# Four-layer DiT stack of self-attention, cross-attention and MLP blocks

A Trainium2 kernel in raw Bass, and a series of changes to it. Each change is traced through the code, then its result is given.

The kernel sends 16 sequences of 256 tokens through the four entries of `LAYERS`, two sequences at a time in two slots, with a hardware loop of `ITERS` = 2 trips per layer and four rounds unrolled in each trip. `chain` lists the steps of one slot, `schedule` merges the two slots' chains into one list, and `Plan` numbers the uses of shared buffers along that list: the PSUM tensors `gen`, `score` and `pv`, and the ring of probabilities. The tensor engine fills PSUM, the scalar and vector engines empty it, GpSimd computes reciprocal roots and adds biases, and the sync engine issues the loads and stores. Semaphores such as `gen_full`, `gen_moved`, `xhat_ready` and `pv_moved` order the engines, and `Counts.val` turns a planned use into the value to wait for. Before the loops, `prepare` zeroes one slot's stacks on the vector engine and the other's on GpSimd, and `init_done` holds the tensor and scalar engines until both are ready.

## The inputs

The reference program's inputs, by name, type and shape:

~~~text
x: float32 [16, 256, 256]
cond_1024: float32 [16, 256]
ctx_1024: float32 [16, 77, 256]
mask_BxS2_bf1: bool [16, 77]
mask_SxS_bk0: bool [256, 256]
L0_xcond_adaLN_W: float32 [256, 2304]
L0_xcond_adaLN_b: float32 [2304]
L0_xcond_norm1_w: float32 [256]
L0_xcond_qkv_W: float32 [256, 768]
L0_xcond_attn_out_W: float32 [256, 256]
L0_xcond_normc_w: float32 [256]
L0_xcond_cq_W: float32 [256, 256]
L0_xcond_ck_W: float32 [256, 256]
L0_xcond_cv_W: float32 [256, 256]
L0_xcond_co_W: float32 [256, 256]
L0_xcond_norm2_w: float32 [256]
L0_xcond_mlp_W1: float32 [256, 1024]
L0_xcond_mlp_b1: float32 [1024]
L0_xcond_mlp_W2: float32 [1024, 256]
L0_xcond_mlp_b2: float32 [256]
L1_xcond_Wq: float32 [256, 256]
L1_xcond_bq: float32 [256]
L1_xcond_Wkv: float32 [256, 512]
L1_xcond_bkv: float32 [512]
L1_xcond_Wp: float32 [256, 256]
L1_xcond_bp: float32 [256]
L1_xcond_Wss_q: float32 [256, 512]
L1_xcond_bss_q: float32 [512]
L1_xcond_Wss_kv: float32 [256, 512]
L1_xcond_bss_kv: float32 [512]
L2_xcond_W_mod: float32 [256, 1536]
L2_xcond_b_mod: float32 [1536]
L2_xcond_W_qkv: float32 [256, 768]
L2_xcond_b_qkv: float32 [768]
L2_xcond_W_proj: float32 [256, 256]
L2_xcond_b_proj: float32 [256]
L2_xcond_W_qc: float32 [256, 256]
L2_xcond_b_qc: float32 [256]
L2_xcond_W_kvc: float32 [256, 512]
L2_xcond_b_kvc: float32 [512]
L2_xcond_W_cproj: float32 [256, 256]
L2_xcond_b_cproj: float32 [256]
L2_xcond_W_mlp1: float32 [256, 1024]
L2_xcond_b_mlp1: float32 [1024]
L2_xcond_W_mlp2: float32 [1024, 256]
L2_xcond_b_mlp2: float32 [256]
L3_xcond_ln1_w: float32 [512, 256]
L3_xcond_ln1_b: float32 [512]
L3_xcond_ln2_w: float32 [512, 256]
L3_xcond_ln2_b: float32 [512]
L3_xcond_ln3_w: float32 [512, 256]
L3_xcond_ln3_b: float32 [512]
L3_xcond_qkv_w: float32 [768, 256]
L3_xcond_sa_out_w: float32 [256, 256]
L3_xcond_q_w: float32 [256, 256]
L3_xcond_k_w: float32 [256, 256]
L3_xcond_v_w: float32 [256, 256]
L3_xcond_ca_out_w: float32 [256, 256]
L3_xcond_ffn_w1: float32 [1024, 256]
L3_xcond_ffn_b1: float32 [1024]
L3_xcond_ffn_w2: float32 [256, 1024]
L3_xcond_ffn_b2: float32 [256]
~~~

## The kernel

This version passes the check below. Parts that the changes do not touch are left out, as marked.

~~~python
from contextlib import ExitStack
import concourse.bass as bass
from concourse import mybir
F32 = mybir.dt.float32
F32R = mybir.dt.float32r
BF16 = mybir.dt.bfloat16
U8 = mybir.dt.uint8
ALU = mybir.AluOpType
ACT = mybir.ActivationFunctionType
AX_X = mybir.AxisListType.X
P = 128
B, S, D = 16, 256, 256
H, HD = 16, 16
CTX = 77
CTXP = CTX + 1
FF = 4 * D
TC = S // P
FC = D // P
FFC = FF // P
PAIRS = H // 2
SLOTS = 2
ROUNDS = B // SLOTS
PER_LOOP = 4
ITERS = ROUNDS // PER_LOOP
SCALE = HD ** -0.5
MASKED = 2.0 ** 120
VW = 32
HG = P // VW
NG = H // HG
HALVES = 2
class Block:
    def __init__(self, kind, mod=None, rope=False, mask=False, gate=None, qkv_bias=False, out_bias=False,
                 ctx=None, ctx_mod=None, gelu=None):
        self.kind, self.mod, self.rope, self.mask, self.gate = kind, mod, rope, mask, gate
        self.qkv_bias, self.out_bias, self.ctx, self.ctx_mod, self.gelu = qkv_bias, out_bias, ctx, ctx_mod, gelu
class Layer:
    def __init__(self, name, eps, rope_period, mod0, mods, gate0, gates, blocks):
        self.name, self.eps, self.rope_period, self.blocks = name, eps, rope_period, blocks
        self.mod0, self.mods, self.gate0, self.gates = mod0, mods, gate0, gates
        self.nb = len(blocks)
        self.all = blocks * PER_LOOP
        self.attn = [k for k, b in enumerate(self.all) if b.kind != "mlp"]
LAYERS = [
    Layer("L0", 1e-5, P, 0, 3, 0, 3, [
        Block("self", mod=0, rope=True, mask=True, gate=0),
        Block("cross", mod=1, gate=1, mask=True, ctx="raw"),
        Block("mlp", mod=2, gate=2, out_bias=True, gelu="tanh")]),
    Layer("L1", 1e-5, None, 3, 2, None, 0, [
        Block("cross", mod=0, qkv_bias=True, out_bias=True, ctx="norm", ctx_mod=1)]),
    Layer("L2", 1e-6, None, 5, 2, 3, 2, [
        Block("self", mod=0, qkv_bias=True, out_bias=True, gate=0),
        Block("cross", qkv_bias=True, out_bias=True, ctx="norm"),
        Block("mlp", mod=1, gate=1, out_bias=True, gelu="tanh")]),
    Layer("L3", 1e-5, S, 7, 3, None, 0, [
        Block("self", mod=0, rope=True),
        Block("cross", mod=1, rope=True, ctx="raw"),
        Block("mlp", mod=2, out_bias=True, gelu="erf")]),
]
N_MOD = 10
N_GATE = 5
def score_uses(blk):
    return PAIRS if blk.kind == "self" else PAIRS // 2
LAG = 0.0
def block_parts(layer, k):
    blk = layer.all[k]
    entry = [("cp", 0)] if k % layer.nb == 0 else []
    entry += [("ln", 0), ("nx", 0), ("xT", 0)]
    if blk.kind == "mlp":
        return [], entry, [("up", 0), ("up", 1), ("xb", 0)] + [("up", j) for j in range(2, FFC // 2)], [("down", c) for c in range(TC)]
    n = score_uses(blk) // HALVES
    if blk.kind == "cross":
        context = [("cn", 0), ("cT", 0), ("qkv", 1)] + [("stkK", j) for j in range(2)]
        middle = [("qkv", 0), ("stkQ", 0), ("stkQ", 1), ("S", 0), ("S", 1), ("stkQ", 2), ("stkQ", 3), ("mx", 0)]
        middle += [("S", 2), ("maxT", 0), ("S", 3), ("mx", 1), ("ST", 0), ("maxT", 1), ("ST", 1)]
    else:
        context = []
        middle = [("qkv", 0), ("qkv", 1)] + [(name, j) for j in range(2) for name in ("stkQ", "stkK")]
        middle += [("S", 0), ("S", 1), ("qkv", 2), ("stkQ", 2), ("stkK", 2), ("S", 2), ("S", 3), ("mx", 0), ("stkQ", 3), ("stkK", 3)]
        middle += [("S", 4), ("maxT", 0), ("S", 5), ("ST", 0), ("S", 6), ("ST", 1), ("S", 7), ("mx", 1), ("ST", 2), ("maxT", 1), ("ST", 3)]
    if blk.out_bias:
        middle.insert(middle.index(("S", 0)), ("xb", 0))
    if blk.kind == "cross":
        middle += [("W", 0), ("ST", 2), ("W", 1), ("pv", 0), ("ST", 3), ("W", 2), ("oX", 0), ("W", 3)]
    else:
        middle += [("W", 0), ("ST", 4), ("ST", 5), ("W", 1), ("pv", 0), ("ST", 6), ("oX", 0), ("W", 2), ("ST", 7), ("atT", 0), ("W", 3)]
    return context, entry, middle, [("pv", 1), ("oX", 1), ("atT", 1), ("out", 0)]
def chain(layer):
    parts = [[[(k, *step) for step in part] for part in block_parts(layer, k)] for k in range(len(layer.all))]
    out, entered = [], set()
    for k, (context, entry, middle, last) in enumerate(parts):
        blk = layer.all[k]
        if k not in entered:
            out += entry[:-1] + context + entry[-1:]
        elif blk.kind != "cross":
            pass
        else:
            out += entry
        out += middle
        if k + 1 < len(parts) and blk.kind == "mlp":
            out += parts[k + 1][1]
            entered.add(k + 1)
        if blk.kind == "self":
            norm, products, stacks = parts[k + 1][0][:2], parts[k + 1][0][2:3], parts[k + 1][0][3:]
            out[-1:-1] = norm
            out += last[:2] + products + last[2:] + stacks
            entered.add(k + 1)
        else:
            out += last
    return out
def needs(layer, k, name, j):
    blk = layer.all[k]
    n = score_uses(blk) // HALVES if blk.kind != "mlp" else 0
    entry = (k, "xT", 0)
    if name == "ln":
        return [] if k % layer.nb == 0 else [(k - 1, "out", 0)]
    if name == "qkv":
        return [(k, "cT", 0)] if blk.kind == "cross" and j == 1 else [entry]
    if name == "ST":
        return [(k, "maxT", j // n)]
    if name == "W":
        return [(k, "ST", group_fills(blk, j)[-1])] + ([(k, "pv", j // 2 - 1)] if j == 2 else [])
    if name == "S":
        return [(k, "stkQ", j // 2 if blk.kind == "self" else j), (k, "stkK", j // 2)]
    return {"nx": [(k, "ln", 0)], "xT": [(k, "nx", 0)], "cT": [(k, "cn", 0)], "up": [entry], "down": [(k, "up", FFC // 2 - 1)],
            "stkQ": [(k, "qkv", 1 if blk.kind == "self" else 0)], "stkK": [(k, "qkv", 1)],
            "mx": [(k, "S", (j + 1) * n - 1)], "maxT": [(k, "mx", j)],
            "pv": [(k, "W", 2 * j + 1)], "oX": [(k, "pv", j)], "atT": [(k, "oX", j)], "out": [(k, "atT", 1)]}.get(name, [])
def weights(layer, k, name, j):
    blk = layer.all[k]
    whole = blk.kind == "self"
    mask = 0.5 if blk.mask else 0.0
    if name == "qkv":
        if whole and j == 2:
            return [("pe", 1.8), ("dve", 0.8) if blk.qkv_bias else ("act", 1.0)]
        return [("pe", 1.8), ("dve", 2.9 if blk.rope else 2.0 if blk.qkv_bias or not whole else 1.6)]
    return {"cp": [("act", 0.2)], "ln": [("dve", 1.2), ("pool", 0.7)], "nx": [("dve", 0.7)],
            "xT": [("pe", 0.5), ("act", 0.6 if blk.mod is None else 1.0)],
            "cn": [("dve", 1.8 if blk.ctx == "norm" else 0.0)], "cT": [("pe", 0.2), ("act", 0.3)],
            "stkQ": [("pe", 0.5), ("act", 0.5)], "stkK": [("pe", 0.5), ("act", 1.0)] if whole else [("pe", 0.3), ("act", 0.7)],
            "S": [("pe", 0.5 + mask), ("dve", 1.2)] if whole else [("pe", 0.4 + mask / 2), ("dve", 0.8)], "mx": [("dve", 0.4)],
            "maxT": [("pe", 0.3), ("dve", 1.0)], "ST": [("pe", 0.5 + mask * whole), ("act", 1.0)], "W": [("pe", 1.1 if whole else 0.6)],
            "pv": [("act", 0.6)], "oX": [("pe", 0.5), ("dve", 0.7)], "atT": [("pe", 0.3), ("act", 0.4)] if whole else [("pe", 0.5), ("act", 0.6)],
            "out": [("pe", 1.8), ("dve", 0.7 if blk.gate is None else 1.3)], "xb": [("pool", 2.0)],
            "up": [("pe", 1.8), ("act", 0.8)], "down": [("pe", 3.5), ("dve", 0.4 if blk.gate is None else 0.7)]}[name]
HOP = 0.25
PATIENCE = 0.15
TABLE = 1.3
KEEP = 4.0
GEN = 3
def schedule(layer):
    left = [chain(layer) for _ in range(SLOTS)]
    free = {}
    end = {}
    rings = {"gen": [], "score": []}
    table = None
    owner = None
    order = []
    while any(left):
        best = None
        for s in range(SLOTS):
            if not left[s]:
                continue
            k, name, j = left[s][0]
            if name == "ST" and owner not in (None, s):
                continue
            t = max([LAG * s] + [end[(s, *need)] + HOP for need in needs(layer, k, name, j)])
            ring = "gen" if name in GEN_STEPS else "score" if name in ("S", "ST") else None
            depth = GEN if ring == "gen" else 2
            if ring and len(rings[ring]) >= depth:
                t = max(t, rings[ring][-depth] + HOP)
            shares = weights(layer, k, name, j)
            begin = max(t, free.get(shares[0][0], 0.0))
            changes = name in ("ST", "up") and table not in (None, name)
            rank = begin + PATIENCE * shares[0][1] + KEEP * changes
            if best is None or rank < best[0]:
                best = (rank, begin, s, shares, ring, changes)
        _, begin, s, shares, ring, changes = best
        k, name, j = left[s].pop(0)
        t = begin
        for engine, share in shares:
            t = max(t, free.get(engine, 0.0)) + share + (TABLE if changes and engine == "act" else 0.0)
            free[engine] = t
            t += HOP
        end[(s, k, name, j)] = t - HOP
        if ring:
            rings[ring].append(t - HOP)
        table = name if name in ("ST", "up") else table
        owner = s if name == "ST" else None if (name, j) == ("pv", 1) else owner
        order.append((k, s, name, j))
    return order
def head_group(blk, u):
    return u // 2 if blk.kind == "self" else u
def group_complete(blk, u):
    return blk.kind == "cross" or u % 2 == 1
def chunks_of(blk, h):
    return [h] if blk.kind == "self" else list(range(FC))
def group_fills(blk, g):
    return (2 * g, 2 * g + 1) if blk.kind == "self" else (g,)
FROM_ONE = ("gen0", "gen1", "gen2", "max0", "max1", "exp0", "exp1", "weighed", "pv", "split")
GEN_STEPS = ("xT", "cT", "qkv", "stkQ", "stkK", "maxT", "oX", "atT", "out", "up", "down")
PROBS = 4
class Plan:
    def __init__(self, layer):
        self.layer, self.steps = layer, schedule(layer)
        self.gen = {}
        self.score = {}
        self.probs = {}
        self.weighed = {}
        self.pv = {}
        n_gen = sum(step[2] in GEN_STEPS for step in self.steps)
        depth = GEN if n_gen % GEN == 0 else GEN - 1
        n_gen, users, done = 0, [], {(q, b): 0 for q in ("S", "ST") for b in range(2)}
        fills, reader = [], {}
        for step in self.steps:
            k, s, name, j = step
            if name in GEN_STEPS:
                self.gen[step] = (n_gen % depth, n_gen // depth)
                n_gen += 1
            if name in ("S", "ST"):
                b = len(users) % 2
                before = users[-2] if len(users) > 1 else "ST"
                self.score[step] = (b, done["S", b], done["ST", b], before)
                done[name, b] += 1
                users.append(name)
            if name == "ST":
                n = len(fills)
                self.probs[step] = (n % PROBS, reader[fills[n - PROBS]] + 1 if n >= PROBS else 0)
                fills.append(step)
            if name == "W":
                for u in group_fills(layer.all[k], j):
                    reader[(k, s, "ST", u)] = len(self.weighed)
                self.weighed[step] = len(self.weighed)
                if j == 0:
                    self.pv[(k, s)] = len(self.pv)
        assert n_gen % depth == 0 and len(users) % 2 == 0 and len(fills) % PROBS == 0 and users[-2:] == ["ST", "ST"]
        links = sum(links_of(layer, b) for b in layer.all) * SLOTS
        self.count = {**{f"gen{b}": n_gen // depth if b < depth else 0 for b in range(GEN)}, "max0": done["S", 0], "max1": done["S", 1], "exp0": done["ST", 0], "exp1": done["ST", 1],
                      "score": len(users) // 2, "weighed": len(self.weighed), "pv": HALVES * len(self.pv), "link": links, "block": len(layer.all),
                      "attn": len(layer.attn), "half": HALVES * len(layer.attn), "rows": 2 * HALVES * len(layer.attn), "split": 2 * len(layer.attn), "cnorm": sum(b.ctx == "norm" for b in layer.all),
                      "copies": COPIES[layer.name] * PER_LOOP, "gated": sum(b.gate is not None and b.out_bias for b in layer.all),
                      "biased": sum(b.out_bias for b in layer.all)}
COPIES = {"L0": 3, "L1": 1, "L2": 1, "L3": 1}
# ... lines 243 to 255 left out
def dit_stack(nc, a):
# ... lines 257 to 263 left out
    with keep:
        def sb(name, shape, dt=F32, stack=keep):
            return stack.enter_context(nc.sbuf_tensor(name, shape, dt))
        def sem(name):
            return keep.enter_context(nc.semaphore(name))
        score = [keep.enter_context(nc.psum_tensor(f"score{b}", [P, 2, 512], F32)) for b in range(2)]
        pv = keep.enter_context(nc.psum_tensor("pv", [P, NG // HALVES, S], F32))
        gen = [keep.enter_context(nc.psum_tensor(f"gen{b}", [P, 512], F32)) for b in range(GEN)]
# ... lines 272 to 282 left out
        gates_dram = nc.dram_tensor("gates_scratch", (B, N_GATE * D), F32, kind="Internal").ap()
        x_dram = nc.dram_tensor("x_scratch", (B, S, D), F32, kind="Internal").ap()
# ... lines 285 to 293 left out
        with ExitStack() as pro:
# ... lines 295 to 326 left out
            with nc.Block() as block:
                @block.sync
                def _(sp):
                    for dst, src in const_loads:
                        sp.dma_start(dst, src).then_inc(const_loaded, 16)
                    for key, name in ada_loads:
                        sp.dma_start(ada[key][:, :, :], a[name].rearrange("(c p) n -> p c n", p=P)).then_inc(adaln_loaded, 16)
                    sp.wait_ge(gates_ready, 3)
                    sp.dma_start(gates_dram, gates[:, :]).then_inc(gates_stored, 16)
                    sp.wait_ge(gates_stored, 16)
                @block.scalar
                def _(act):
                    act.wait_ge(const_loaded, 16 * len(const_loads))
                    act.activation(expT[:, :, :], condT[:, :, :], ACT.Exp, scale=-1.0).then_inc(silu_exp_done, 1)
                @block.vector
                def _(dve):
                    links = [0]
                    def link(ins):
                        links[0] += 1
                        ins.then_inc(pro_link, 1)
                        dve.wait_ge(pro_link, links[0])
                    dve.memset(ones_bf[:, :], 1.0)
                    dve.memset(minus_half[:, :], -0.5)
                    dve.memset(ones16[:, :], 1.0)
                    dve.wait_ge(const_loaded, 16 * len(const_loads))
                    dve.wait_ge(silu_exp_done, 1)
                    link(dve.tensor_scalar(expT[:, :, :], expT[:, :, :], 1.0, None, ALU.add))
# ... lines 354 to 378 left out
                def _(pe):
                    pe.wait_ge(const_loaded, 16 * len(const_loads))
                    pe.wait_ge(adaln_loaded, 16 * len(ada_loads))
                    pe.wait_ge(cond_ready, 1)
                    half = N_MOD * 2 * FC // 2
# ... lines 384 to 408 left out
        def per_slot(name, shape, dt=F32):
            return [sb(f"{name}{s}", shape, dt) for s in range(SLOTS)]
# ... lines 411 to 493 left out
        def weight_dmas(li, kind):
            out = []
            for key, names in weight_loads[li].items():
                if block_of[key] == kind:
                    width = w[key].shape[2] // len(names)
                    for i, name in enumerate(names):
                        out.append((w[key][:, :, i * width:(i + 1) * width], a[name].rearrange("(c p) n -> p c n", p=P)))
            for key, name in bias_loads[li].items():
                if block_of[key] == kind:
                    out.append((b1[:, :], a[name]) if key == "b1" else (bias[key][:, :], a[name].partition_broadcast(P)))
            return out
        loads_through = {kind: [16 * sum(len(weight_dmas(j, kind)) for j in range(li + 1)) for li in range(len(LAYERS))]
                         for kind in kinds}
        class Counts:
            def __init__(self, li, it):
                self.li, self.it, self.layer, self.plan = li, it, LAYERS[li], plans[li]
            def val(self, what, n):
                start = 1 if what in FROM_ONE else 0
                return self.it * self.plan.count[what] + (base[self.li][what] + n + start)
            def loads(self, k):
                return self.it * (16 * PER_LOOP) + 16 * (self.li * ROUNDS + k // self.layer.nb + 1)
            def copies(self, k):
                return self.val("copies", COPIES[self.layer.name] * (k // self.layer.nb + 1))
            def batch(self, k, s):
                return self.it * (PER_LOOP * SLOTS) + ((k // self.layer.nb) * SLOTS + s)
            def first(self, k):
                return k % self.layer.nb == 0
            def cnorm(self, k):
                return sum(b.ctx == "norm" for b in self.layer.all[0:k + 1])
            def biased(self, k):
                return sum(b.out_bias for b in self.layer.all[0:k + 1])
            def wait_normed(self, eng, k, s):
                eng.wait_ge(xhat_ready[s], self.val("block", k + 1))
            def attn(self, k):
                return self.layer.attn.index(k)
            def wait_moved(self, eng, step):
                b, n = self.plan.gen[step]
                eng.wait_ge(gen_moved[b], self.val(f"gen{b}", n + 1))
            def wait_filled(self, eng, step):
                b, n = self.plan.gen[step]
                eng.wait_ge(gen_full[b], self.val(f"gen{b}", n + 1))
                return gen[b], gen_moved[b]
            def wait_scores(self, eng, step):
                b, n_max, n_exp, _ = self.plan.score[step]
                eng.wait_ge(score_full[b], self.val("score", n_max + n_exp + 1))
                return b
        def gates_through(counts, k):
            before = sum(layer.gates > 0 for layer in LAYERS[0:counts.li])
            return counts.it * (16 * PER_LOOP) + 16 * (before * ROUNDS + k // counts.layer.nb + 1)
        def stored_before(counts, k):
            return counts.it * (16 * PER_LOOP) + 16 * (counts.li * ROUNDS + k // counts.layer.nb + 1)
        def prepare(eng, s):
            parts = qk_tok[s][:, :, :, :, :, :].bitcast(F32)
            for c in range(TC):
                eng.memset(parts[:, c, :, :, 0, :], 0.0)
            eng.memset(k_stack[s][:, :, :, :].bitcast(F32), 0.0)
            eng.memset(max_tok[s][:, :, :].bitcast(F32), 0.0)
            eng.memset(krow[s][:, :, :], 0.0)
            eng.memset(v_one[s][:, :, :, :], 0.0).then_inc(init_zeroed[s], 1)
            eng.wait_ge(init_zeroed[s], 1)
            eng.memset(v_one[s][:, :, :, HD:HD + 1], 1.0)
            for p in range(PAIRS):
                for part in range(2):
                    ins = eng.memset(parts[:, :, 1, 2 * p:2 * p + 2, 0, part * PAIRS + p], 1.0)
            ins.then_inc(init_done, 1)
        def max_rows(s, h, t):
            rows, pairs = slice(64 * t, 64 * t + 2 * PAIRS), PAIRS // HALVES
            return (q_stack[s][rows, h * pairs:(h + 1) * pairs, :],
                    maxT[s][rows, :].bitcast(F32).unsqueeze(1).to_broadcast([2 * PAIRS, pairs, S]))
        with nc.Block() as block:
            @block.sync
            def _(sp):
                def load_kind(li, kind):
                    if not weight_dmas(li, kind):
                        return
                    before = [j for j in range(li) if weight_dmas(j, kind)]
                    if before:
                        j = before[-1]
                        k = [b.kind for b in LAYERS[j].blocks].index(kind)
                        for s in range(SLOTS):
                            sp.wait_ge(x_ready[s], base[j]["block"] + (ROUNDS - 1) * LAYERS[j].nb + k + 1)
                    for dst, src in weight_dmas(li, kind):
                        sp.dma_start(dst, src).then_inc(w_loaded[kind], 16)
                def load_x(li, s, seq):
                    src = a["x"] if li == 0 else x_dram
                    sp.dma_start(x_in[s][:, :, :], src[seq].rearrange("(c p) d -> p c d", p=P)).then_inc(x_loaded[s], 16)
                def load_ctx(s, seq):
                    sp.dma_start(ctx_in[s][:, :], a["ctx"][seq]).then_inc(ctx_loaded[s], 16)
                def load_gate(layer, s, seq):
                    src = gates_dram[seq, layer.gate0 * D:(layer.gate0 + layer.gates) * D].partition_broadcast(P)
                    sp.dma_start(gate[s][:, 0:layer.gates, :].rearrange("p g d -> p (g d)"), src).then_inc(gate_loaded[s], 16)
                def store_x(li, s, seq):
                    dst = a["out"] if li == len(LAYERS) - 1 else x_dram
                    sp.dma_start(dst[seq].rearrange("(c p) d -> p c d", p=P), x[s][:, :, :]).then_inc(x_stored[s], 16)
                blocks_before = [0]
# ... lines 589 to 641 left out
                for s in range(SLOTS):
                    sp.wait_ge(x_stored[s], 16 * (len(LAYERS) * ROUNDS + 1))
            @block.tensor
            def _(pe):
                pe.wait_ge(init_done, SLOTS)
                def fill(counts, step):
                    b, n = counts.plan.gen[step]
                    pe.wait_ge(gen_moved[b], counts.val(f"gen{b}", n))
                    return gen[b], gen_full[b]
                def fill_scores(counts, step):
                    b, n_max, n_exp, before = counts.plan.score[step]
                    if before == "S":
                        pe.wait_ge(max_done[b], counts.val(f"max{b}", n_max))
                    else:
                        pe.wait_ge(exp_done[b], counts.val(f"exp{b}", n_exp))
                    return score[b], score_full[b]
                def project(out, xT, weight, cols):
                    for fc in range(FC):
                        mm = pe.matmul(out, xT[:, fc], weight[:, fc, cols], start=fc == 0, stop=fc == FC - 1)
                    return mm
                def transpose_tokens(counts, step, src):
                    buf, full = fill(counts, step)
                    for fc in range(FC):
                        for c in range(TC):
                            mm = pe.transpose(buf[:, fc * S + c * P:fc * S + c * P + P], src[:, c, fc * P:fc * P + P], ident[:, :])
                    mm.then_inc(full, 1)
                def transpose_ctx(counts, k, s, blk):
                    if blk.ctx == "norm":
                        pe.wait_ge(chat_ready[s], counts.val("cnorm", counts.cnorm(k)))
                        src = chat[s]
                    else:
                        pe.wait_ge(ctx_loaded[s], counts.loads(k))
                        src = ctx_in[s]
                    buf, full = fill(counts, (k, s, "cT", 0))
                    for fc in range(FC):
                        mm = pe.transpose(buf[:, fc * P:fc * P + CTX], src[:, fc * P:fc * P + P], ident[0:CTX, 0:CTX])
                    mm.then_inc(full, 1)
                def project_in(counts, k, s, blk, j):
                    context = blk.kind == "cross" and j == 1
                    counts.wait_moved(pe, (k, s, "cT" if context else "xT", 0))
                    pe.wait_ge(w_loaded[blk.kind], loads_through[blk.kind][counts.li])
                    buf, full = fill(counts, (k, s, "qkv", j))
# ... lines 684 to 747 left out
                def weigh(counts, k, s, blk, g):
# ... lines 749 to 755 left out
                    if within == 0:
                        pe.wait_ge(pv_moved, counts.val("pv", HALVES * counts.plan.pv[(k, s)] + half))
                    for kc in range(chunks):
                        for i in range(HG):
# ... lines 760 to 765 left out
                def transpose_back(counts, k, s, h):
                    pe.wait_ge(pv_moved, counts.val("pv", HALVES * counts.plan.pv[(k, s)] + h + 1))
                    buf, full = fill(counts, (k, s, "oX", h))
                    per_half = NG // HALVES
                    for c in range(TC):
                        for i in range(per_half):
                            at_col = (c * per_half + i) * P
                            mm = pe.transpose(buf[:, at_col:at_col + P], oT[s][:, h * per_half + i, c * P:c * P + P], ident[:, :])
                    mm.then_inc(full, 1)
                def transpose_output(counts, k, s, blk, h):
                    counts.wait_moved(pe, (k, s, "oX", h))
                    buf, full = fill(counts, (k, s, "atT", h))
                    for i, fc in enumerate(chunks_of(blk, h)):
                        for c in range(TC):
                            at_col = i * S + c * P
                            mm = pe.transpose(buf[:, at_col:at_col + P], at[s][:, c, fc * P:fc * P + P], ident[:, :])
                    mm.then_inc(full, 1)
                def project_out(counts, k, s, blk):
                    counts.wait_moved(pe, (k, s, "atT", HALVES - 1))
                    buf, full = fill(counts, (k, s, "out", 0))
                    for c in range(TC):
                        mm = project(buf[:, c * D:c * D + D], atT[s][:, :, c * P:c * P + P], w["so" if blk.kind == "self" else "co"], slice(0, D))
                    mm.then_inc(full, 1)
                def mlp_up(counts, k, s, j):
                    if j == 0:
                        counts.wait_moved(pe, (k, s, "xT", 0))
                        pe.wait_ge(w_loaded["mlp"], loads_through["mlp"][counts.li])
                    buf, full = fill(counts, (k, s, "up", j))
                    for i in range(2):
                        col = (2 * j + i) * P
                        for fc in range(FC):
                            mm = pe.matmul(buf[:, i * S:i * S + S], w["w1"][:, fc, col:col + P], xnT[s][:, fc, :],
                                           start=fc == 0, stop=fc == FC - 1)
                    mm.then_inc(full, 1)
                def mlp_down(counts, k, s, c):
                    counts.wait_moved(pe, (k, s, "up", FFC // 2 - 1))
                    buf, full = fill(counts, (k, s, "down", c))
                    for j in range(FFC):
                        mm = pe.matmul(buf[:, 0:D], hT[s][:, j, c * P:c * P + P], w["w2"][:, j, :], start=j == 0, stop=j == FFC - 1)
                    mm.then_inc(full, 1)
# ... lines 806 to 842 left out
            def _(act):
                act.wait_ge(init_done, SLOTS)
                def modulated(counts, out, buf, s, pair, width, stride, moved):
                    for fc in range(FC):
                        col = (pair * 2) * FC + fc
                        ins = act.activation(out[:, fc, :], buf[:, fc * stride:fc * stride + width], ACT.Identity,
                                             bias=mod[s][:, col + FC:col + FC + 1], scale=mod[s][:, col:col + 1])
                    ins.then_inc(moved, 1)
                for li, layer in enumerate(LAYERS):
                    with act.Fori(0, ITERS) as it:
                        counts = Counts(li, it)
                        for step in counts.plan.steps:
# ... lines 855 to 902 left out
                            elif name == "pv":
                                per_half = NG // HALVES
                                act.wait_ge(weighed, counts.val("weighed", counts.plan.weighed[(k, s, "W", (j + 1) * per_half - 1)] + 1))
                                act.copy(oT[s][:, j * per_half:(j + 1) * per_half, :], pv[:, :, :]).then_inc(pv_moved, 1)
                            elif name == "atT":
                                buf, moved = counts.wait_filled(act, step)
                                chunks = chunks_of(blk, j)
                                act.copy(atT[s][:, chunks[0]:chunks[-1] + 1, :], buf[:, 0:len(chunks) * S].rearrange("p (f t) -> p f t", t=S)).then_inc(moved, 1)
                            elif name == "up":
                                if j == 0:
                                    act.wait_ge(w_loaded["mlp"], loads_through["mlp"][li])
                                buf, moved = counts.wait_filled(act, step)
                                for i in range(2):
# ... lines 916 to 918 left out
            @block.gpsimd
            def _(pool):
                def add_bias(counts, k, s, blk):
                    counts.wait_normed(pool, k, s)
                    old = x_in[s] if counts.first(k) else x[s]
                    if counts.first(k):
                        pool.wait_ge(x_stored[s], stored_before(counts, k))
                    pool.wait_ge(w_loaded[blk.kind], loads_through[blk.kind][counts.li])
                    add = bias[out_bias[blk.kind]]
                    if blk.gate is not None:
                        pool.wait_ge(gate_loaded[s], gates_through(counts, k))
                        n = sum(b.gate is not None and b.out_bias for b in counts.layer.all[0:k + 1])
                        pool.tensor_tensor(gated_bias[s][:, :], add[:, :], gate[s][:, blk.gate, :], ALU.mult).then_inc(gated[s], 1)
                        pool.wait_ge(gated[s], counts.val("gated", n))
                        add = gated_bias[s]
                    pool.tensor_tensor(x[s][:, :, :], old[:, :, :], add[:, :].unsqueeze(1).to_broadcast([P, TC, D]), ALU.add).then_inc(biased[s], 1)
                prepare(pool, 1)
                for li, layer in enumerate(LAYERS):
                    with pool.Fori(0, ITERS) as it:
                        counts = Counts(li, it)
                        for k, s, name, j in counts.plan.steps:
                            blk = layer.all[k]
                            if name == "ln":
                                pool.wait_ge(var_ready[s], counts.val("block", k + 1))
                                pool.tensor_tensor(rstd[s][:, :], var_eps[s][:, :], minus_half[:, :], ALU.pow).then_inc(rstd_ready[s], 1)
                            elif name == "cn" and blk.ctx == "norm":
                                pool.wait_ge(c_var_ready[s], counts.val("cnorm", counts.cnorm(k)))
                                pool.tensor_tensor(c_rstd[s][:, :], c_var_eps[s][:, :], minus_half[0:CTX, 0:1], ALU.pow).then_inc(c_rstd_ready[s], 1)
                            elif name == "xb":
                                add_bias(counts, k, s, blk)
            @block.vector
            def _(dve):
# ... lines 951 to 954 left out
                    dve.sem_inc(x_stored[s], 16)
                links = {"n": 0}
                splits = {}
                def link(counts, ins):
                    links["n"] += 1
                    ins.then_inc(dve_link, 1)
                    dve.wait_ge(dve_link, counts.val("link", links["n"]))
                def statistics(counts, k, s):
                    src = x_in[s] if counts.first(k) else x[s]
                    if counts.first(k):
                        dve.wait_ge(x_loaded[s], counts.loads(k))
                    else:
                        dve.wait_ge(x_ready[s], counts.val("block", k))
                    for c in range(TC):
                        ins = dve.bn_stats(stats[s][:, c, :], src[:, c, :])
                    link(counts, ins)
                    dve.memset(pause[:, :], 0.0)
                    for c in range(TC):
                        ins = dve.bn_aggr(mean_var[s][:, c, :], stats[s][:, c, :])
                    link(counts, ins)
                    dve.tensor_scalar(var_eps[s][:, :], mean_var[s][:, :, 1], counts.layer.eps, None, ALU.add).then_inc(var_ready[s], 1)
                def normalise(counts, k, s):
                    src = x_in[s] if counts.first(k) else x[s]
                    dve.wait_ge(rstd_ready[s], counts.val("block", k + 1))
                    for c in range(TC):
                        ins = dve.tensor_scalar(xhat[s][:, c, :], src[:, c, :], mean_var[s][:, c, 0:1], rstd[s][:, c:c + 1],
                                                ALU.subtract, ALU.mult)
                    ins.then_inc(xhat_ready[s], 1)
                def context_norm(counts, k, s):
                    dve.wait_ge(ctx_loaded[s], counts.loads(k))
                    if counts.layer.gates:
                        dve.wait_ge(biased[s], counts.val("biased", counts.biased(k - 1)))
                    link(counts, dve.bn_stats(c_stats[s][:, :], ctx_in[s][:, :]))
                    dve.memset(pause[:, :], 0.0)
                    link(counts, dve.bn_aggr(c_mean_var[s][:, :], c_stats[s][:, :]))
                    dve.tensor_scalar(c_var_eps[s][:, :], c_mean_var[s][:, 1:2], counts.layer.eps, None, ALU.add).then_inc(c_var_ready[s], 1)
                    dve.wait_ge(c_rstd_ready[s], counts.val("cnorm", counts.cnorm(k)))
                    dve.tensor_scalar(chat[s][:, :], ctx_in[s][:, :], c_mean_var[s][:, 0:1], c_rstd[s][:, 0:1],
                                      ALU.subtract, ALU.mult).then_inc(chat_ready[s], 1)
                def rotate(counts, out, src, cos, sin, moved):
                    n = len(src.shape)
                    lo, hi = (slice(None),) * (n - 1) + (slice(0, HD // 2),), (slice(None),) * (n - 1) + (slice(HD // 2, HD),)
                    ra, rb = like(rope_a, src), like(rope_b, src)
                    dve.tensor_tensor(ra, src, cos, ALU.mult)
                    dve.tensor_tensor(rb[lo], src[hi], sin[lo], ALU.mult)
                    ins = dve.tensor_tensor(rb[hi], src[lo], sin[hi], ALU.mult)
                    if moved is not None:
                        ins.then_inc(moved[0], 1)
                        dve.wait_ge(moved[0], moved[1])
                    else:
                        link(counts, ins)
                    link(counts, dve.tensor_tensor(out, ra, rb, ALU.add))
                def like(t, src):
                    if len(src.shape) == 3:
                        return t[0:src.shape[0], 0:src.shape[1], :]
                    return t[:, :, :].rearrange("p (c h) d -> p c h d", c=src.shape[1])
                def moved_value(counts, step):
                    b, n = counts.plan.gen[step]
                    return gen_moved[b], counts.val(f"gen{b}", n + 1)
                def split(counts, s, jobs):
                    tok = qk_tok[s]
                    for src, n, c, t in jobs:
                        rows = slice(1, 3) if t == 0 else slice(1, 4, 2)
                        ins = dve.tensor_copy(tok[0:n, c, t, :, rows, :], src.unsqueeze(2).to_broadcast([n, H, 2, HD]))
                    link(counts, ins)
                    for src, n, c, t in jobs:
                        ins = dve.tensor_tensor(tok[0:n, c, t, :, 3 if t == 0 else 2, :], src, tok[0:n, c, t, :, 1, :].bitcast(F32), ALU.subtract)
                    ins.then_inc(split_ready[s], 1)
                    splits[s] += 1
                    splits["last"] = s
# ... lines 1025 to 1081 left out
                def maximum(counts, k, s, blk, u):
                    step = (k, s, "S", u)
                    b = counts.wait_scores(dve, step)
                    if blk.kind == "self":
                        src, n = score[b][:, :, :].rearrange("p c (h k) -> p c h k", h=2), 2
                    else:
                        src, n = score[b][:, :, 0:4 * CTXP].rearrange("p c (h k) -> p c h k", h=4)[:, :, :, 0:CTX], 4
                    dve.tensor_reduce(row_max[s][:, :, n * u:n * u + n], src, AX_X, ALU.max).then_inc(max_done[b], 1)
                def negate_maximum(counts, k, s, blk, h):
                    n, pairs = score_uses(blk) // HALVES, PAIRS // HALVES
                    b, n_max, _, _ = counts.plan.score[(k, s, "S", h * n + n - 1)]
                    dve.wait_ge(max_done[b], counts.val(f"max{b}", n_max + 1))
                    src = row_max[s][:, :, :].rearrange("p c (q two) -> p c two q", two=2)[:, :, :, h * pairs:(h + 1) * pairs]
                    dst = max_tok[s][:, :, :].rearrange("p c (two n) -> p c two n", two=2)
# ... lines 1096 to 1101 left out
                def spread_maximum(counts, k, s, h):
                    step = (k, s, "maxT", h)
                    buf, moved = counts.wait_filled(dve, step)
                    dve.tensor_copy(maxT[s][:, :], buf[:, 0:S]).then_inc(moved, 1)
                    counts.wait_moved(dve, step)
                    dve.tensor_copy(*max_rows(s, h, 0)).then_inc(max_rows_ready[s], 1)
                def divide(counts, k, s, h):
                    buf, moved = counts.wait_filled(dve, (k, s, "oX", h))
                    heads = buf[:, :].rearrange("p (c h v) -> p c h v", c=TC, v=VW)
                    total = rsum[s][:, :, h * H // HALVES:(h + 1) * H // HALVES]
                    link(counts, dve.reciprocal(total, heads[:, :, :, HD]))
                    dve.tensor_tensor(at[s][:, :, h * P:h * P + P].rearrange("p c (h d) -> p c h d", d=HD), heads[:, :, :, 0:HD],
                                      total.unsqueeze(3).to_broadcast([P, TC, H // HALVES, HD]), ALU.mult).then_inc(moved, 1)
# ... lines 1115 to 1162 left out
def kernel(**inputs):
    import numpy as np
    import concourse.bacc as bacc
    from concourse.bass_utils import run_bass_kernel_spmd
    def get(name):
        return np.ascontiguousarray(inputs[name])
    def turned(name):
        return np.ascontiguousarray(np.asarray(inputs[name]).T)
    def columns(v):
        return np.ascontiguousarray(np.asarray(v).reshape(-1, P).T)
    L = {n: f"L{n}_xcond_" for n in range(4)}
# ... lines 1174 to 1180 left out
    def part(v, i):
        return v[i * D:(i + 1) * D]
# ... lines 1183 to 1213 left out
    for name, v in arrays.items():
        feed[f"in_{name}"] = v
        aps[name] = nc.dram_tensor(f"in_{name}", v.shape, mybir.dt.from_np(v.dtype), kind="ExternalInput").ap()
    aps["out"] = nc.dram_tensor("out_x", (B, S, D), F32, kind="ExternalOutput").ap()
# ... lines 1218 to 1221 left out
~~~

## The check

Each version is built for the chip and then run in the instruction-level simulator with its race detector on. The run must end, and the outputs must be finite and agree with the reference within bounds. A version can fail by a data race (a PSUM bank conflict among them), a semaphore race, a deadlock, NaN or inf, wrong values, a read of memory that it has not written, or a refusal by the build. The simulator fills memory that was never written with NaN and refuses most reads of bytes that still belong to an earlier tile.

## Change 1, to the kernel above

This one passes the check and is taken as given; some later changes start from it.

~~~diff
--- before.py
+++ after.py
@@ -144,15 +144,12 @@
             "up": [("pe", 1.8), ("act", 0.8)], "down": [("pe", 3.5), ("dve", 0.4 if blk.gate is None else 0.7)]}[name]
 HOP = 0.25
 PATIENCE = 0.15
-TABLE = 1.3
-KEEP = 4.0
 GEN = 3
 def schedule(layer):
     left = [chain(layer) for _ in range(SLOTS)]
     free = {}
     end = {}
     rings = {"gen": [], "score": []}
-    table = None
     owner = None
     order = []
     while any(left):
@@ -170,21 +167,19 @@
                 t = max(t, rings[ring][-depth] + HOP)
             shares = weights(layer, k, name, j)
             begin = max(t, free.get(shares[0][0], 0.0))
-            changes = name in ("ST", "up") and table not in (None, name)
-            rank = begin + PATIENCE * shares[0][1] + KEEP * changes
+            rank = begin + PATIENCE * shares[0][1]
             if best is None or rank < best[0]:
-                best = (rank, begin, s, shares, ring, changes)
-        _, begin, s, shares, ring, changes = best
+                best = (rank, begin, s, shares, ring)
+        _, begin, s, shares, ring = best
         k, name, j = left[s].pop(0)
         t = begin
         for engine, share in shares:
-            t = max(t, free.get(engine, 0.0)) + share + (TABLE if changes and engine == "act" else 0.0)
+            t = max(t, free.get(engine, 0.0)) + share
             free[engine] = t
             t += HOP
         end[(s, k, name, j)] = t - HOP
         if ring:
             rings[ring].append(t - HOP)
-        table = name if name in ("ST", "up") else table
         owner = s if name == "ST" else None if (name, j) == ("pv", 1) else owner
         order.append((k, s, name, j))
     return order
~~~

## Change 2, on top of change 1

~~~diff
--- before.py
+++ after.py
@@ -541,7 +541,9 @@
             parts = qk_tok[s][:, :, :, :, :, :].bitcast(F32)
             for c in range(TC):
                 eng.memset(parts[:, c, :, :, 0, :], 0.0)
-            eng.memset(k_stack[s][:, :, :, :].bitcast(F32), 0.0)
+            for t in range(2):
+                eng.memset(k_stack[s][64 * (1 - t):64 * (1 - t) + 64, :, t, :].bitcast(F32), 0.0)
+            eng.memset(k_stack[s][:, :, :, CTX:CTXP].bitcast(F32), 0.0)
             eng.memset(max_tok[s][:, :, :].bitcast(F32), 0.0)
             eng.memset(krow[s][:, :, :], 0.0)
             eng.memset(v_one[s][:, :, :, :], 0.0).then_inc(init_zeroed[s], 1)
~~~

In `prepare`, the single memset of all of `k_stack[s]` becomes two memsets of opposite 64-partition halves, one per `t`, plus one of column `CTX` on all partitions. Two things are to be checked: whether every `k_stack[s]` element the score matmuls read is written by a memset or a `stkK` copy first, and whether the memsets overlapping at column `CTX` are ordered as the race detector requires.

For `t` = 0 the new memset writes partitions 64 to 127, for `t` = 1 partitions 0 to 63, and the third writes column `CTX` on all 128. The rest is left to the `stkK` copies. `pe.wait_ge(init_done, SLOTS)` holds every score matmul until both `prepare` calls end, so the memsets are met first.

`prepare(pool, 1)` runs on GpSimd, whose eight cores take an instruction's partitions in sixteens from its start. The memset of `parts[:, c, :, :, 0, :]` with `c` = 1 covers 128 partitions, so core 4 writes 64 to 79. The next memset starts at partition 64, so core 0 writes 64 to 79. The Trainium skill's GPSIMD page says a core begins the next instruction once its own share is done, and asks for a wait on the earlier instruction's semaphore where an instruction reads partitions that a different core wrote. The only such wait in `prepare`, on `init_zeroed[s]`, comes after `v_one`. Two cores may write those partitions at once: a race, although the tensors differ.

Column `CTX` is a second fault: cores 0 to 3, then 4 to 7, write its partitions 64 to 127 without a wait. It comes two memsets later.

Verdict: it fails with a data race.

Result: the version failed with a data race.

~~~text
RaceCondition: Serialization hazard (Pool instruction with Q7 core 4 writing SBUF partitions 64-79 then Pool instruction with Q7 core 0 writing SBUF partitions 64-79): the earlier instruction is Pool instruction #6 and engine Pool is only synchronized with Pool instructions through #4 when the current instruction issues; two Q7 cores both reading, or both writing, the same 16 SBUF partitions at the same time can corrupt data and hang the Pool engine (seen on trn2 hardware). Make the Pool engine wait for the earlier instruction's completion before it issues the current one.
Earlier instruction:
I-20339 :  PL Memset out=[dt.float32@qk_tok1_set+2048:[[4096, 128], [64, 32], [1, 16]]] mode=Const constant=0 
Current instruction:
I-20340 :  PL Memset out=[dt.float32@k_stack1_set+262144:[[4096, 64], [512, 8], [1, 256]]] mode=Const constant=0 
~~~

## Change 3, to the kernel above

~~~diff
--- before.py
+++ after.py
@@ -976,6 +976,8 @@
                 def normalise(counts, k, s):
                     src = x_in[s] if counts.first(k) else x[s]
                     dve.wait_ge(rstd_ready[s], counts.val("block", k + 1))
+                    if k and counts.layer.all[k - 1].kind == "mlp":
+                        counts.wait_moved(dve, (k - 1, s, "xT", 0))
                     for c in range(TC):
                         ins = dve.tensor_scalar(xhat[s][:, c, :], src[:, c, :], mean_var[s][:, c, 0:1], rstd[s][:, c:c + 1],
                                                 ALU.subtract, ALU.mult)
~~~

Before `normalise` writes `xhat[s]` for a block that follows an `mlp` block, the vector engine now also waits until that block's `xT` step has been moved out of its `gen` buffer. Two things are to be checked: whether the awaited `gen_moved` count is reached without any work queued behind this wait, and whether `xhat[s]` is free at `k == 0`, where the wait is skipped.

The `mlp` blocks are `k` = 2, 5, 8, 11 of L0, L2 and L3, so the new wait runs at `k` = 3, 6, 9. Every block has an `("xT", 0)` step, so `plan.gen` holds the key. The scalar engine raises the awaited count in `modulated`, by `ins.then_inc(moved, 1)`. That move needs `transpose_tokens` of block `k - 1`, which needs that block's `nx` and a `gen` buffer released by a use numbered earlier in `self.steps`. `chain` places block `k`'s entry after the `up` steps of block `k - 1`, so everything needed comes before this `nx`, and the count only grows.

At `k == 0` the condition is false, and neither `schedule` nor `Plan` is touched. The slot's last work in the trip or layer before was `down`, or in L1 a cross block's `out`, both of which `weights` has the vector engine empty. The tensor engine issued either one after that block's `xhat[s]` transposes. The Trainium skill's TensorE page says matmuls complete in program order, so those `gen_full` increments cover the reads.

Verdict: it passes the check.

Result: the version passed the check.

## Change 4, on top of change 1

~~~diff
--- before.py
+++ after.py
@@ -60,7 +60,6 @@
 N_GATE = 5
 def score_uses(blk):
     return PAIRS if blk.kind == "self" else PAIRS // 2
-LAG = 0.0
 def block_parts(layer, k):
     blk = layer.all[k]
     entry = [("cp", 0)] if k % layer.nb == 0 else []
@@ -125,7 +124,7 @@
             "stkQ": [(k, "qkv", 1 if blk.kind == "self" else 0)], "stkK": [(k, "qkv", 1)],
             "mx": [(k, "S", (j + 1) * n - 1)], "maxT": [(k, "mx", j)],
             "pv": [(k, "W", 2 * j + 1)], "oX": [(k, "pv", j)], "atT": [(k, "oX", j)], "out": [(k, "atT", 1)]}.get(name, [])
-def weights(layer, k, name, j):
+def shares(layer, k, name, j):
     blk = layer.all[k]
     whole = blk.kind == "self"
     mask = 0.5 if blk.mask else 0.0
@@ -143,46 +142,73 @@
             "out": [("pe", 1.8), ("dve", 0.7 if blk.gate is None else 1.3)], "xb": [("pool", 2.0)],
             "up": [("pe", 1.8), ("act", 0.8)], "down": [("pe", 3.5), ("dve", 0.4 if blk.gate is None else 0.7)]}[name]
 HOP = 0.25
-PATIENCE = 0.15
+TABLE = 1.3
 GEN = 3
+SCORES = 2
+BEAM = 40
+ENGINES = ("pe", "act", "dve", "pool")
+class Merge:
+    def __init__(self):
+        self.order = ()
+        self.done = (0,) * SLOTS
+        self.end = ((),) * SLOTS
+        self.free = {engine: 0.0 for engine in ENGINES}
+        self.rings = {"gen": (-HOP,) * GEN, "score": (-HOP,) * SCORES}
+        self.owner = None
+        self.table = None
+    def then(self, s, step):
+        if step.name == "ST" and self.owner not in (None, s):
+            return None
+        new = Merge()
+        new.order = (self.order, s)
+        t = max([0.0] + [self.end[s][i] + HOP for i in step.needs])
+        if step.ring:
+            t = max(t, self.rings[step.ring][0] + HOP)
+        change = step.name in ("ST", "up") and self.table not in (None, step.name)
+        new.free = dict(self.free)
+        for engine, share in step.shares:
+            t = max(t, new.free[engine]) + share + (TABLE if change and engine == "act" else 0.0)
+            new.free[engine] = t
+            t += HOP
+        t -= HOP
+        new.rings = {**self.rings, step.ring: self.rings[step.ring][1:] + (t,)} if step.ring else self.rings
+        new.table = step.name if step.name in ("ST", "up") else self.table
+        new.owner = s if step.name == "ST" else None if (step.name, step.j) == ("pv", 1) else self.owner
+        new.end = tuple(e + (t,) if i == s else e for i, e in enumerate(self.end))
+        new.done = tuple(n + (i == s) for i, n in enumerate(self.done))
+        return new
+    def cost(self):
+        return self.free["pe"] + 0.5 * self.free["dve"] + 0.3 * self.free["act"] + 0.25 * sum(e[-1] for e in self.end if e)
+class Step:
+    def __init__(self, layer, position, k, name, j):
+        self.k, self.name, self.j = k, name, j
+        self.shares = shares(layer, k, name, j)
+        self.needs = [position[need] for need in needs(layer, k, name, j)]
+        self.ring = "gen" if name in GEN_STEPS else "score" if name in ("S", "ST") else None
 def schedule(layer):
-    left = [chain(layer) for _ in range(SLOTS)]
-    free = {}
-    end = {}
-    rings = {"gen": [], "score": []}
-    owner = None
-    order = []
-    while any(left):
-        best = None
-        for s in range(SLOTS):
-            if not left[s]:
-                continue
-            k, name, j = left[s][0]
-            if name == "ST" and owner not in (None, s):
-                continue
-            t = max([LAG * s] + [end[(s, *need)] + HOP for need in needs(layer, k, name, j)])
-            ring = "gen" if name in GEN_STEPS else "score" if name in ("S", "ST") else None
-            depth = GEN if ring == "gen" else 2
-            if ring and len(rings[ring]) >= depth:
-                t = max(t, rings[ring][-depth] + HOP)
-            shares = weights(layer, k, name, j)
-            begin = max(t, free.get(shares[0][0], 0.0))
-            rank = begin + PATIENCE * shares[0][1]
-            if best is None or rank < best[0]:
-                best = (rank, begin, s, shares, ring)
-        _, begin, s, shares, ring = best
-        k, name, j = left[s].pop(0)
-        t = begin
-        for engine, share in shares:
-            t = max(t, free.get(engine, 0.0)) + share
-            free[engine] = t
-            t += HOP
-        end[(s, k, name, j)] = t - HOP
-        if ring:
-            rings[ring].append(t - HOP)
-        owner = s if name == "ST" else None if (name, j) == ("pv", 1) else owner
-        order.append((k, s, name, j))
-    return order
+    position = {step: i for i, step in enumerate(chain(layer))}
+    steps = [Step(layer, position, *step) for step in chain(layer)]
+    merges = [Merge()]
+    for _ in range(SLOTS * len(steps)):
+        best = {}
+        for merge in merges:
+            for s in range(SLOTS):
+                new = merge.then(s, steps[merge.done[s]]) if merge.done[s] < len(steps) else None
+                key = new and (new.done, new.owner)
+                if new and (key not in best or new.cost() < best[key].cost()):
+                    best[key] = new
+        merges = sorted(best.values(), key=Merge.cost)[0:BEAM]
+    order, link = [], min(merges, key=lambda merge: max(merge.free.values())).order
+    while link:
+        link, s = link
+        order.append(s)
+    at = [0] * SLOTS
+    result = []
+    for s in reversed(order):
+        step = steps[at[s]]
+        at[s] += 1
+        result.append((step.k, s, step.name, step.j))
+    return result
 def head_group(blk, u):
     return u // 2 if blk.kind == "self" else u
 def group_complete(blk, u):
@@ -971,6 +997,8 @@
                 def normalise(counts, k, s):
                     src = x_in[s] if counts.first(k) else x[s]
                     dve.wait_ge(rstd_ready[s], counts.val("block", k + 1))
+                    if k and counts.layer.all[k - 1].kind == "mlp":
+                        counts.wait_moved(dve, (k - 1, s, "xT", 0))
                     for c in range(TC):
                         ins = dve.tensor_scalar(xhat[s][:, c, :], src[:, c, :], mean_var[s][:, c, 0:1], rstd[s][:, c:c + 1],
                                                 ALU.subtract, ALU.mult)
~~~

A beam search over `Merge` states replaces the greedy `schedule`, and `normalise` gains a wait on the preceding `mlp` block's `xT` step. Two things are to be checked: whether that `gen_moved` wait, with the existing ones, orders every `xhat[s]` write after the `transpose_tokens` read of its old contents, and whether the merged order satisfies the assertion in `Plan` and lets every semaphore wait be met.

After a self or cross block, the slot's `nx` follows `divide`, which waits for `oX`. The tensor engine fills `oX` after that block's `xT`, and the Trainium skill's TensorE page has matmuls complete in program order. After an `mlp` block `chain` puts the next entry before `down`, and the new wait covers it: the awaited count is reached only after the scalar engine has seen `transpose_tokens` finish. At `k == 0` the slot's last `down` or `oX` is already behind. So every `xhat[s]` write follows the read, whatever the merge.

Self, cross and `mlp` blocks have 19, 16 and 7 `gen` steps: 42 × 8 = 336 = 3 × 112, and L1's 128 uses depth 2. Score uses number 192 or 64, fills 96 or 32. `owner` keeps one slot's `ST` steps unmixed until its `pv` 1, and the last owner finds the other slot's `S` steps done, so the list ends in two `ST`. `then` only appends a chain's next step, and `Plan` numbers `gen`, `score`, probability and `pv` uses along the result, so those waits look back at earlier steps. Load counts depend on `k`.

Verdict: it passes the check.

Result: the version passed the check.
